# Decoder layer: cross-attention, clamped self-attention and a gated eight-expert feed-forward

A Trainium2 kernel in raw Bass, and a series of changes to it. Each change is traced through the code, then its result is given.

The kernel normalises `x`, runs cross-attention over key chunks picked from a table, then a self-attention with clamped scores, and then eight gated experts. Each of the five engine queues is written out as its own program, with loops over chunks `t`, batches `b`, score units `u` and experts `e`, and only semaphores order one queue against another. The weights that are split land in the eight tiles of `att_w`, are rounded into the four slots of `w_hi`, and the remainder goes into `w_lo`, so that the tensor engine adds three products per term. Counts on `att_hi_ok`, `att_lo_ok`, `hi_ok` and `lo_ok` say how many splits are finished, and `tile_mm` says how many expert tiles have been used. The eight PSUM banks listed in `banks` are shared by transposes, projections, scores and expert outputs.

## The inputs

The reference program's inputs, by name, type and shape:

~~~text
x: float32 [4, 128, 512]
ctx_1024: float32 [4, 2048, 512]
fside_BxS2_0: float32 [4, 2048]
mask_BxS2_bk0: bool [4, 2048]
L0_xattn_Wq_w: float32 [512, 512]
L0_xattn_Wq_b: float32 [512]
L0_xattn_Wkv_w: float32 [1024, 512]
L0_xattn_Wkv_b: float32 [1024]
L0_xattn_out_w: float32 [512, 512]
L0_xattn_out_b: float32 [512]
L0_attn_Wq: float32 [512, 512]
L0_attn_bq: float32 [512]
L0_attn_Wk: float32 [512, 512]
L0_attn_bk: float32 [512]
L0_attn_Wv: float32 [512, 512]
L0_attn_bv: float32 [512]
L0_attn_Wo: float32 [512, 512]
L0_attn_bo: float32 [512]
L0_ffn_gate_w: float32 [512, 8]
L0_ffn_w1: float32 [8, 512, 2048]
L0_ffn_w2: float32 [8, 2048, 512]
~~~

## The kernel

This version passes the check below. Parts that the changes do not touch are left out, as marked.

~~~python
from contextlib import ExitStack
import concourse.bass as bass
from concourse import mybir
ALU = mybir.AluOpType
ACT = mybir.ActivationFunctionType
AX = mybir.AxisListType
F32 = mybir.dt.float32
F32R = mybir.dt.float32r
BF16 = mybir.dt.bfloat16
I32 = mybir.dt.int32
U8 = mybir.dt.uint8
P = 128
B, T, D = 4, 128, 512
SK = 2048
H, DH = 16, 32
KC = D // P
NCH = SK // P
NJ = B * NCH
STRIPS = P // DH
E, F = 8, 2048
CAP = 2 * T // E
FC = F // P
NQ = F // D
SLOTS = 4
HV = DH + 1
MASKED = 1.0e30
EPS_LN = 1e-5
LO, HI = 1e-7, 1.0 - 1e-7
SCALE = DH ** -0.5
def decoder_layer(nc, x, ctx_t, key_bias, key_mask, wq, bq, wk, bk, wv, bv, wo, bo,
                  sq, sbq, sk, sbk, sv, sbv, so, sbo, gate, w1, w2, out):
    with ExitStack() as ctx:
        def sb(name, shape, dt=F32):
            return ctx.enter_context(nc.sbuf_tensor(name, shape, dt))
        def sem(name):
            return ctx.enter_context(nc.semaphore(name))
# ... lines 37 to 71 left out
        def early(name, shape, dt=F32):
            return attention.enter_context(nc.sbuf_tensor(name, shape, dt))
# ... lines 74 to 80 left out
        v_s = values.enter_context(nc.sbuf_tensor("v_s", [P, B, H, HV], F32))
# ... lines 82 to 87 left out
        def first(name, shape, dt=F32):
            return start.enter_context(nc.sbuf_tensor(name, shape, dt))
# ... lines 90 to 120 left out
        ps = ctx.enter_context(nc.psum_tensor("ps", [P, 4, 512], F32))
        pk = ctx.enter_context(nc.psum_tensor("pk", [P, 512], F32))
        pv = ctx.enter_context(nc.psum_tensor("pv", [P, 512], F32))
        po = ctx.enter_context(nc.psum_tensor("po", [P, 2, 512], F32))
        banks = [ps[:, 0], ps[:, 1], ps[:, 2], ps[:, 3], pk[:], pv[:], po[:, 0], po[:, 1]]
        logits = po[:, 1, 8 * HV:8 * HV + B * E]
        rows3 = nc.dram_tensor("rows3", [NJ, 3, P], BF16, kind="Internal").ap()
        in_mask, in_x, in_wk, in_wv, in_bo, in_sb, in_gate, in_cols = (sem(f"in_{n}") for n in (
            "mask", "x", "wk", "wv", "bo", "sb", "gate", "cols"))
        in_wq, in_wo, in_sq, in_sk, in_sv, in_so = (sem(f"in_{n}") for n in ("wq", "wo", "sq", "sk", "sv", "so"))
        att_hi_ok = sem("att_hi_ok"); att_lo_ok = sem("att_lo_ok")
        rows_out = sem("rows_out")
        consts = sem("consts")
        act_ok = sem("act_ok"); place_mm = sem("place_mm"); place_ok = sem("place_ok")
        pick_ok = sem("pick_ok"); table_mm = sem("table_mm"); table_ok = sem("table_ok"); rows_ok = sem("rows_ok")
        ctx_in = sem("ctx_in"); bias_in = sem("bias_in"); k_mm = sem("k_mm"); v_mm = sem("v_mm")
        k_out = sem("k_out"); v_out = sem("v_out"); s_mm = sem("s_mm"); q_staged = sem("q_staged")
        negm_ok = sem("negm_ok"); alpha_ok = sem("alpha_ok"); p_ok = sem("p_ok"); pt_mm = sem("pt_mm")
        pt_dve = sem("pt_dve"); pt_act = sem("pt_act"); pv_mm = sem("pv_mm"); summed = sem("summed")
        loop_dve = sem("loop_dve")
        var_ok = sem("var_ok"); rstd_ok = sem("rstd_ok")
        dchain = sem("dchain"); pchain = sem("pchain")
        normed = [sem(f"normed{i}") for i in range(5)]
        tr_mm = [sem(f"tr_mm{i}") for i in range(5)]
        tr_hi_ok = [sem(f"tr_hi_ok{i}") for i in range(5)]
# ... lines 146 to 155 left out
        xin_mm = sem("xin_mm"); xin_dve = sem("xin_dve"); xin_act = sem("xin_act")
        back_mm = sem("back_mm"); back_ok = sem("back_ok")
        raw_in = [sem(f"raw_in{i}") for i in range(2 * NQ)]
        hi_ok = sem("hi_ok"); lo_ok = sem("lo_ok")
        tile_mm = sem("tile_mm")
        x_now_ok = sem("x_now_ok"); xin_hi_ok = sem("xin_hi_ok"); xin_staged = sem("xin_staged"); back_staged = sem("back_staged")
        gelu_ok = sem("gelu_ok"); ht_mm = sem("ht_mm"); ht_hi_ok = sem("ht_hi_ok"); ht_lo_ok = sem("ht_lo_ok")
        y_ok = sem("y_ok"); y_hi_ok = sem("y_hi_ok"); y_lo_ok = sem("y_lo_ok"); sc_mm = sem("sc_mm")
        rounded_ok = sem("rounded_ok"); res_ok = sem("res_ok"); stored = sem("stored")
        SPLITS = ((wq_s, 0, in_wq), (wo_s, 2, in_wo), (sq_s, 3, in_sq), (sv_s, 1, in_sv), (sk_s, 0, in_sk), (so_s, 3, in_so))
        TURN_BANKS = [[0, 1, 2, 3], [4, 5, 6, 7], [4, 5, 6, 7], [4] * 4, [4] * 4]
        V2_BANKS = [0, 1, 2, 4]
        def turned(i, b):
            return banks[TURN_BANKS[i][b]].rearrange("p (k t) -> p k t", k=KC)
        def of_batch(tensor, b):
            return tensor[:, :, b * T:(b + 1) * T]
        def chunk_j(eng, t):
            return eng.value_load(table[0:1, bass.ds(t, 1)], min_val=0, max_val=NJ - 1)
        def chunk_b(eng, t):
            return eng.value_load(table[0:1, bass.ds(t + (NJ + 1), 1)], min_val=0, max_val=B - 1)
        def last_chunk(eng):
            eng.wait_ge(table_ok, 2)
            return eng.value_load(table[0:1, 2 * (NJ + 1):2 * (NJ + 1) + 1], min_val=B - 1, max_val=NJ - 1)
        def w_tile(e, i):
            if i < NQ:
                w = w1[bass.ds(e, 1), :, i * D:(i + 1) * D]
            else:
                w = w2[bass.ds(e, 1), (i - NQ) * D:(i - NQ + 1) * D, :]
            return w.rearrange("a (k p) n -> p (a k) n", p=P)
        def prime(eng, *sems):
            for s in sems:
                eng.sem_inc(s, 1)
        block = ctx.enter_context(nc.Block())
        @block.sync
        def _(sp):
# ... lines 191 to 196 left out
            sp.dma_start(bv_b[:], bv.partition_broadcast(P)).then_inc(in_cols, 16)
            sp.dma_start(wq_s, wq.rearrange("(k p) n -> p k n", p=P)).then_inc(in_wq, 16)
            def load_chunk(t):
                j = chunk_j(sp, t)
                sp.dma_start(ctx_s[:], ctx_t[bass.ds(j, 1)].rearrange("a p k n -> (a p) k n")).then_inc(ctx_in, 16)
            def load_bias(t):
                j = chunk_j(sp, t)
                sp.wait_ge(s_mm, t + 1)
                sp.dma_start(bias3[0:3, :], rows3[bass.ds(j, 1)].rearrange("a r n -> (a r) n")).then_inc(bias_in, 16)
            sp.wait_ge(rows_ok, 1)
            sp.dma_start(rows3, kb_3[:]).then_inc(rows_out, 16)
            last = last_chunk(sp)
            load_chunk(0)
            sp.dma_start(wv_s, wv.rearrange("(k p) n -> p k n", p=P)).then_inc(in_wv, 16)
            sp.wait_ge(rows_out, 16)
            sp.wait_ge(consts, 6)
            with sp.Fori(0, last) as t:
                load_bias(t)
                sp.wait_ge(v_mm, t + 2)
                load_chunk(t + 1)
            load_bias(last)
            sp.wait_ge(v_out, last + 1)
            sp.dma_start(bv_b[:], sbv.partition_broadcast(P)).then_inc(in_sb, 16)
            sp.dma_start(bo_b[:], sbo.partition_broadcast(P)).then_inc(in_sb, 16)
            sp.wait_ge(v_mm, last + 2)
            sp.wait_ge(att_lo_ok, 5)
            for i in range(2 * NQ):
                if i == 6:
                    sp.wait_ge(s2_mm, 2 * B)
                sp.dma_start(att_w[:, i], w_tile(0, i)).then_inc(raw_in[i], 16)
            sp.wait_ge(lo_ok, SLOTS)
            with sp.Fori(1, E) as e:
                for i in range(2 * NQ):
                    sp.wait_ge(lo_ok, e * 8 + (i - 7))
                    sp.dma_start(att_w[:, i], w_tile(e, i)).then_inc(raw_in[i], 16)
            for b in range(B):
                sp.wait_ge(res_ok, b + 1)
                sp.dma_start(out[b], x_s[:, b]).then_inc(stored, 16)
            sp.wait_ge(stored, 16 * B)
        @block.gpsimd
        def _(pool):
            g = nc.gpsimd
            def inverse_roots(n):
                for b in range(B):
                    pool.wait_ge(var_ok, n * B + b + 1)
                    g.tensor_tensor(rstd[:, b:b + 1], rstd[:, b:b + 1], minus_half[:, b:b + 1], ALU.pow).then_inc(rstd_ok, 1)
            g.memset(ident[:], 0.0).then_inc(pchain, 1)
# ... lines 244 to 250 left out
            g.iota(iota_s[:], pattern=[[1, CAP]], base=1, channel_multiplier=0,
                   allow_small_or_imprecise_dtypes=True).then_inc(consts, 1)
            pool.wait_ge(pchain, 4)
            g.affine_select(out=ident[:], in_=ident[:], compare_op=ALU.not_equal, fill=1.0, base=0,
                            pattern=[[-1, P]], channel_multiplier=1).then_inc(consts, 1)
# ... lines 256 to 264 left out
            last = last_chunk(pool)
            pool.wait_ge(q_out, 4)
            with pool.Fori(0, last + 1) as t:
                b = chunk_b(pool, t)
                pool.wait_ge(s_mm, t + 1)
                g.tensor_copy(q_now[:], qt[:, bass.ds(b, 1)].rearrange("p a k n -> p (a k) n")).then_inc(q_staged, 1)
            inverse_roots(1)
            for i in range(2):
                pool.wait_ge(att_lo_ok, 5 + i)
                g.memset(att_w[:, 6 + i], 0.0).then_inc(cleared, 1)
            inverse_roots(2)
            pool.wait_ge(o2_mm, B)
            for b in range(B):
                pool.wait_ge(norm_hi_ok, b + 1)
                if b:
                    pool.wait_ge(norm_lo_ok, b)
                g.tensor_tensor(norm_lo[:, b], norm[:, b], norm_hi[:, b], ALU.subtract).then_inc(norm_lo_ok, 1)
            pool.wait_ge(norm_lo_ok, B)
            pool.wait_ge(raw_in[3], 16)
            pool.wait_ge(lo_ok, 3)
            g.tensor_copy(w_hi[:, 3], att_w[:, 3]).then_inc(hi_ok, 1)
            pool.wait_ge(hi_ok, 4)
            g.tensor_tensor(w_lo[:, 3], att_w[:, 3], w_hi[:, 3], ALU.subtract).then_inc(lo_ok, 1)
            pool.wait_ge(lo_ok, 4)
            def stage_input(e):
                pool.wait_ge(tile_mm, e * 8 - 4)
                now = xin[:, :, bass.ds(e, 1)].rearrange("p k a n -> p (k a) n")
                g.tensor_copy(x_now[:], now).then_inc(x_now_ok, 1)
                g.tensor_copy(xin_hi[:], now).then_inc(x_now_ok, 1)
                pool.wait_ge(x_now_ok, e * 2)
                g.tensor_tensor(xin_lo[:], x_now[:], xin_hi[:], ALU.subtract).then_inc(xin_staged, 1)
            def stage_back(e):
                g.tensor_copy(back_now[:], back[:, bass.ds(e, 1), :].rearrange("p a n -> p (a n)")).then_inc(back_staged, 1)
            pool.wait_ge(back_ok, 4)
            stage_back(0)
            with pool.Fori(1, E) as e:
                stage_input(e)
                pool.wait_ge(sc_mm, e)
                stage_back(e)
        @block.scalar
        def _(act):
            a = nc.scalar
            prime(act, pt_act)
            def split_att(n):
                w, slot, landed = SPLITS[n]
                act.wait_ge(landed, 16)
                a.copy(w_hi[:, slot], w).then_inc(att_hi_ok, 1)
            def transposed(i, b):
                act.wait_ge(tr_mm[i], b + 1)
                a.copy(of_batch(tr_hi, b), turned(i, b)).then_inc(tr_hi_ok[i], 1)
            def k_evacuate(t):
                act.wait_ge(k_mm, t + 1)
                for c in range(KC):
                    ins = a.activation(kt_s[:, c], pk[:, c * P:(c + 1) * P], ACT.Identity, bias=cols[:, 1, c:c + 1])
                ins.then_inc(k_out, 1)
            def softmax_chunk(t, more):
# ... lines 321 to 330 left out
                act.wait_ge(pt_mm, 4 * t + 4)
                a.copy(big_b[:, 3 * KC:4 * KC].rearrange("p h k -> p (h k)"), ps[:, 3]).then_inc(pt_act, 1)
            last = last_chunk(act)
            split_att(0)
            act.dma_start(wo_s, wo.rearrange("(k p) n -> p k n", p=P)).then_inc(in_wo, 16)
            act.dma_start(bo_b[:], bo.partition_broadcast(P)).then_inc(in_bo, 16)
            for w, s, landed in ((sq, sq_s, in_sq), (sv, sv_s, in_sv), (sk, sk_s, in_sk), (so, so_s, in_so)):
# ... lines 338 to 348 left out
            with act.Fori(0, last) as t:
                softmax_chunk(t, True)
            softmax_chunk(last, False)
            for i in (1, 2):
                for b in range(B):
                    transposed(i, b)
            for c in range(KC):
                act.wait_ge(q2_mm, c + 1)
                a.activation(qt[:, :, c], banks[4 + c].rearrange("p (b t) -> p b t", b=B), ACT.Identity,
                             bias=cols[:, 2, c:c + 1]).then_inc(q2_act, 1)
            split_att(5)
            def split_first(i, used):
                act.wait_ge(raw_in[i], 16)
                act.wait_ge(used, KC)
                a.copy(w_hi[:, i], att_w[:, i]).then_inc(hi_ok, 1)
            def widen(b):
                act.wait_ge(q2_out, KC)
                act.wait_ge(cleared, min(b, 1) + 1)
                if b >= 2:
                    act.wait_ge(s2_mm, 2 * b - 2)
                for c in range(STRIPS):
                    r = slice(c * DH, (c + 1) * DH)
                    a.copy(q_wide[r, b % 2, c], qt[r, b]).then_inc(wide_ok, 1)
            for c in range(KC):
                act.wait_ge(k2_mm, c + 1)
                a.activation(kt2[:, :, c], ps[:, c].rearrange("p (b t) -> p b t", b=B), ACT.Identity,
                             bias=cols[:, 3, c:c + 1]).then_inc(q2_act, 1)
                if c == 1:
                    split_first(2, o_mm)
                else:
                    if c < 3:
                        widen(c // 2)
            split_first(0, k2_mm)
            def exps2(u):
                half = big_a if u % 2 == 0 else big_b
                act.wait_ge(s2_clamped, u + 1)
                if u >= 2:
                    act.wait_ge(pv2_mm, u - 1)
                a.activation(half[:, 8:16], half[:, 0:8], ACT.Exp).then_inc(e2_ok, 1)
            def gate_transposed(b):
                act.wait_ge(tr_mm[4], b + 1)
                a.copy(tr_gate[:, b], turned(4, b)).then_inc(tr_hi_ok[4], 1)
            exps2(0)
            exps2(1)
            widen(2)
            split_first(1, v2_mm)
            for u in range(2 * B):
                if u + 2 < 2 * B:
                    exps2(u + 2)
                if u == 1:
                    widen(3)
                if u == 2:
                    transposed(3, 0)
                if u == 3:
                    transposed(3, 1)
                if u == 5:
                    gate_transposed(0)
                    transposed(3, 2)
                if u == 6:
                    gate_transposed(1)
            transposed(3, B - 1)
            gate_transposed(2)
            for b in range(B):
                if b == B - 1:
                    gate_transposed(3)
                act.wait_ge(normed[4], b + 1)
                a.copy(norm_hi[:, b], norm[:, b]).then_inc(norm_hi_ok, 1)
            act.wait_ge(g_sub, 1)
            a.activation(gsm[:, 2], gsm[:, 1], ACT.Exp).then_inc(g_exp, 1)
            for i in range(4):
                c = 2 * i + 1
# ... lines 420 to 423 left out
            act.wait_ge(xin_act, 4)
            a.copy(xin_hi[:], xin[:, :, 0]).then_inc(xin_hi_ok, 1)
            def split_hi(e, i):
                act.wait_ge(raw_in[i], e * 16 + 16)
                act.wait_ge(tile_mm, e * 8 + (i - SLOTS + 1))
                a.copy(w_hi[:, i % SLOTS], att_w[:, i]).then_inc(hi_ok, 1)
            def gelu(e, q):
                act.wait_ge(tile_mm, e * 8 + (q + 1))
                if q >= 2 or not isinstance(e, int):
                    act.wait_ge(ht_mm, e * 4 + (q - 1))
                a.activation(h_s[:, q % 2], (pk, pv)[q % 2][:], ACT.Gelu_apprx_tanh).then_inc(gelu_ok, 1)
            def transposed_hi(e, q):
                act.wait_ge(ht_mm, e * 4 + (q + 1))
                a.copy(ht_hi[:, q * 4:q * 4 + 4].rearrange("p c n -> p (c n)"), po[:, 1]).then_inc(ht_hi_ok, 1)
            def expert(e, more):
                gelu(e, 0)
# ... lines 440 to 454 left out
                if not isinstance(e, int) or e > 0:
                    act.wait_ge(sc_mm, e)
                a.copy(y_hi[:], y_s[:]).then_inc(y_hi_ok, 1)
            expert(0, True)
            with act.Fori(1, E - 1) as e:
# ... lines 460 to 462 left out
        def _(dve):
# ... lines 464 to 466 left out
            def link(ins):
                ins.then_inc(dchain, 1)
                links[0] += 1
                dve.wait_ge(dchain, links[0])
            def statistics(b):
                link(v.bn_stats(stats[:, b], x_s[:, b]))
                link(v.bn_aggr(aggr[:, b], stats[:, b]))
                v.tensor_scalar(rstd[:, b:b + 1], aggr[:, b, 1:2], EPS_LN, None, ALU.add).then_inc(var_ok, 1)
            def normed_batch(i, b):
                ln_count[0] += 1
                dve.wait_ge(rstd_ok, ln_count[0])
                v.tensor_scalar(norm[:, b], x_s[:, b], aggr[:, b, 0:1], rstd[:, b:b + 1],
                                ALU.subtract, ALU.mult).then_inc(normed[i], 1)
            def transposed(i, b):
                dve.wait_ge(tr_hi_ok[i], b + 1)
                v.tensor_tensor(of_batch(tr_lo, b), turned(i, b), of_batch(tr_hi, b), ALU.subtract).then_inc(tr_lo_ok[i], 1)
            def split_att(n):
                w, slot, _ = SPLITS[n]
                dve.wait_ge(att_hi_ok, n + 1)
                v.tensor_tensor(w_lo[:, slot], w, w_hi[:, slot], ALU.subtract).then_inc(att_lo_ok, 1)
            def heads(ap):
                return ap.rearrange("p (g j d) -> p j g d", j=STRIPS, d=DH)
# ... lines 489 to 520 left out
            def v_evacuate(t):
                dve.wait_ge(v_mm, t + 2)
                v.tensor_tensor(v_s[:, 0].rearrange("p (j g) d -> p j g d", j=STRIPS)[:, :, :, 0:DH],
                                heads(pv[:]), heads(bv_b[:]), ALU.add).then_inc(v_out, 1)
# ... lines 525 to 540 left out
            def softmax_chunk(t, more):
# ... lines 542 to 549 left out
                v.tensor_scalar(negm[:], mnew[:], -1.0, None, ALU.mult).then_inc(negm_ok, 1)
                v.tensor_tensor(mdiff[:], rm, mnew[:], ALU.subtract).then_inc(negm_ok, 1)
                dve.wait_ge(negm_ok, 2 * t + 2)
                v.tensor_tensor(rm, mc[:], rm, ALU.max).then_inc(loop_dve, 1)
# ... lines 554 to 568 left out
            softmax_chunk(last, False)
            dve.wait_ge(summed, last + 2)
            link(v.tensor_scalar(norm_c[:], run_max[:], -0.1 * MASKED, None, ALU.is_gt))
            link(v.tensor_tensor(run_max[:], norm_c[:], state[:, :, :, DH], ALU.mult))
# ... lines 573 to 580 left out
            def cross_output(b):
                dve.wait_ge(o_mm, b + 1)
                link(v.tensor_tensor(x_s[:, b], x_s[:, b], ps[:, b], ALU.add))
                statistics(b)
# ... lines 585 to 593 left out
            def values_out(b):
                dst = v_s[:, b].rearrange("p (j g) d -> p j g d", j=STRIPS)[:, :, :, 0:DH]
                dve.wait_ge(v2_mm, b + 1)
                link(v.tensor_tensor(dst, heads(banks[V2_BANKS[b]]), heads(bv_b[:]), ALU.add))
                v.tensor_scalar(dst, dst, LO, HI, ALU.max, ALU.min).then_inc(v2_out, 1)
            dve.wait_ge(in_sb, 32)
            values_out(0)
            values_out(1)
            transposed(2, 3)
            values_out(2)
            for c in range(KC):
                dve.wait_ge(q2_act, c + 1)
                link(v.tensor_scalar(qt[:, :, c], qt[:, :, c], SCALE, LO, ALU.mult, ALU.max))
                v.tensor_scalar(qt[:, :, c], qt[:, :, c], HI, None, ALU.min).then_inc(q2_out, 1)
            def split_first(n, i):
                dve.wait_ge(hi_ok, n + 1)
                v.tensor_tensor(w_lo[:, i], att_w[:, i], w_hi[:, i], ALU.subtract).then_inc(lo_ok, 1)
            split_att(5)
            for c in range(KC):
                dve.wait_ge(q2_act, KC + c + 1)
                v.tensor_scalar(kt2[:, :, c], kt2[:, :, c], LO, HI, ALU.max, ALU.min).then_inc(k2_out, 1)
                if c == 1:
                    split_first(0, 2)
            values_out(B - 1)
            def clamp_scores(u):
                half = big_a if u % 2 == 0 else big_b
                dve.wait_ge(s2_mm, u + 1)
                if u >= 2:
                    dve.wait_ge(e2_ok, u - 1)
                v.tensor_scalar(half[:, 0:8].rearrange("p h k -> p (h k)"),
                                ps[:, 2 * (u % 2):2 * (u % 2) + 2].rearrange("p c n -> p (c n)"),
                                LO, HI, ALU.max, ALU.min).then_inc(s2_clamped, 1)
            def normalise(u):
                b, c = u // 2, u % 2
                o3 = po[:, c, 0:8 * HV].rearrange("p (h d) -> p h d", d=HV)
                dve.wait_ge(pv2_mm, u + 1)
                if u:
                    dve.wait_ge(pv2_out, u)
                link(v.reciprocal(mc[:, 0:8], o3[:, :, DH]))
                dst = heads(norm[:, b])[:, 2 * c:2 * c + 2]
                ins = v.tensor_tensor(dst, o3[:, :, 0:DH].rearrange("p (j g) d -> p j g d", j=2),
                                      mc[:, 0:8].rearrange("p (j g) -> p j g", j=2).unsqueeze(3).broadcast_to([P, 2, KC, DH]),
                                      ALU.mult)
                ins.then_inc(pv2_out, 1)
                if c == 1:
                    dve.wait_ge(pv2_out, u + 1)
                    v.tensor_scalar(norm[:, b], norm[:, b], LO, HI, ALU.max, ALU.min).then_inc(normed[3], 1)
            def self_bias(b):
                dve.wait_ge(o2_mm, b + 1)
                link(v.tensor_tensor(norm[:, b], pv[:], bo_b[:], ALU.add))
                v.tensor_scalar(norm[:, b], norm[:, b], LO, HI, ALU.max, ALU.min).then_inc(o2_out, 1)
            def self_residual(b):
                dve.wait_ge(o2_out, b + 1)
                link(v.tensor_tensor(x_s[:, b], x_s[:, b], norm[:, b], ALU.add))
                statistics(b)
            clamp_scores(0)
            clamp_scores(1)
            split_first(1, 0)
            for u in range(2 * B):
                normalise(u)
                if u == 7:
                    self_residual(2)
                if u + 2 < 2 * B:
                    clamp_scores(u + 2)
                if u == 2:
                    transposed(3, 0)
                if u in (3, 5):
                    b = u // 2 - 1
                    self_bias(b)
                    transposed(3, b + 1)
                    self_residual(b)
                    normed_batch(4, b)
                if u == 6:
                    self_bias(2)
                if u == 0:
                    split_first(2, 1)
            transposed(3, 3)
            normed_batch(4, 2)
            self_bias(3)
            self_residual(3)
            normed_batch(4, 3)
            def by_batch(i):
                return gsm[:, i].rearrange("p (b e) -> p b e", b=B)
            def wide(i):
                return gred[:, i].unsqueeze(2).broadcast_to([P, B, E])
            g_psum = logits[:].rearrange("p (b e) -> p b e", b=B)
            dve.wait_ge(g_mm, B)
            link(v.tensor_reduce(gred[:, 0], g_psum, AX.X, ALU.max))
            v.tensor_tensor(by_batch(1), g_psum, wide(0), ALU.subtract).then_inc(g_sub, 1)
            dve.wait_ge(g_exp, 1)
            link(v.tensor_reduce(gred[:, 1], by_batch(2), AX.X, ALU.add))
# ... lines 685 to 710 left out
            dve.wait_ge(xin_hi_ok, 1)
            v.tensor_tensor(xin_lo[:], xin[:, :, 0], xin_hi[:], ALU.subtract).then_inc(xin_staged, 1)
            for i in range(2):
                dve.wait_ge(back_mm, i + 1)
                v.tensor_reduce(gcol[:, 4 * i:4 * i + 4], (pk, pv)[i][:].rearrange("p (e t) -> p e t", e=4), AX.X, ALU.add).then_inc(back_ok, 1)
                v.tensor_scalar(back[:, 4 * i:4 * i + 4].rearrange("p e t -> p (e t)"), (pk, pv)[i][:], 0.0, None, ALU.is_gt).then_inc(back_ok, 1)
            def split_lo(e, i):
                dve.wait_ge(hi_ok, e * 8 + (i + 1))
                v.tensor_tensor(w_lo[:, i % SLOTS], att_w[:, i], w_hi[:, i % SLOTS], ALU.subtract).then_inc(lo_ok, 1)
            def transposed_lo(e, q):
                dve.wait_ge(ht_hi_ok, e * 4 + (q + 1))
                part = slice(q * 4, q * 4 + 4)
                v.tensor_tensor(ht_lo[:, part].rearrange("p c n -> p (c n)"), po[:, 1],
                                ht_hi[:, part].rearrange("p c n -> p (c n)"), ALU.subtract).then_inc(ht_lo_ok, 1)
            def expert(e, more):
                for q in range(NQ):
# ... lines 727 to 739 left out
                dve.wait_ge(y_hi_ok, e + 1)
                v.tensor_tensor(y_lo[:], y_s[:], y_hi[:], ALU.subtract).then_inc(y_lo_ok, 1)
            expert(0, True)
            with dve.Fori(1, E - 1) as e:
# ... lines 744 to 751 left out
        def _(pe):
            mm = nc.tensor.matmul
            def k_project(t):
                pe.wait_ge(ctx_in, t * 16 + 16)
                if not isinstance(t, int):
                    pe.wait_ge(k_out, t)
                for g in range(KC):
                    for k in range(KC):
                        ins = mm(pk[:, g * P:(g + 1) * P], wk_s[:, k, g * P:(g + 1) * P], ctx_s[:, k], start=k == 0, stop=k == KC - 1)
                ins.then_inc(k_mm, 1)
            def v_project(t, k):
                if k == 0 and not isinstance(t, int):
                    pe.wait_ge(v_out, t)
                ins = mm(pv[:], ctx_s[:, k], wv_s[:, k], start=k == 0, stop=k == KC - 1, skip_group_check=True)
                if k == KC - 1:
                    ins.then_inc(v_mm, 1)
            def turn_batch(i, b):
                pe.wait_ge(normed[i], b + 1)
                for k in range(KC):
                    ins = nc.tensor.transpose(turned(i, b)[:, k], norm[:, b, k * P:(k + 1) * P], ident[:])
                ins.then_inc(tr_mm[i], 1)
            def product(dst, pairs):
                for n, (l, r) in enumerate(pairs):
                    ins = mm(dst, l, r, start=n == 0, stop=n == len(pairs) - 1, skip_group_check=True)
                return ins
            def project_t(slot, dst, done):
                for g in range(KC):
                    cols_g = slice(g * P, (g + 1) * P)
                    product(dst[g], [(w[:, slot, k, cols_g], t[:, k]) for k in range(KC)
                                     for w, t in ((w_hi, tr_hi), (w_lo, tr_hi), (w_hi, tr_lo))]).then_inc(done, 1)
            def project(slot, b, dst, done):
                now = slice(b * T, (b + 1) * T)
                product(dst, [(t[:, k, now], w[:, slot, k]) for k in range(KC)
                              for w, t in ((w_hi, tr_hi), (w_lo, tr_hi), (w_hi, tr_lo))]).then_inc(done, 1)
            prime(pe, v_mm, s_mm)
            pe.wait_ge(consts, 11)
# ... lines 788 to 793 left out
            last = last_chunk(pe)
            def scores(t):
                pe.wait_ge(bias_in, t * 16 + 16)
                pe.wait_ge(q_staged, t + 1)
                pe.wait_ge(k_out, t + 1)
                pe.wait_ge(pt_dve, t * 3 + 1)
                pe.wait_ge(pt_act, t + 1)
                for c in range(STRIPS):
                    mm(ps[:, c].rearrange("p (g k) -> p g k", g=KC), ones3[:], bias3[:].unsqueeze(1).broadcast_to([P, KC, P]),
                       start=True, stop=False, skip_group_check=True)
                for g in range(KC):
                    for c in range(STRIPS):
                        r = slice(c * DH, (c + 1) * DH)
                        ins = mm(ps[:, c, g * P:(g + 1) * P], q_now[r, g], kt_s[r, g], start=False, stop=True, skip_group_check=True)
                ins.then_inc(s_mm, 1)
            def turn_probs(t, c):
                pe.wait_ge(p_ok, t * 4 + (c + 1))
                for g in range(KC):
                    ins = nc.tensor.transpose(ps[:, c, g * P:(g + 1) * P], big_a[:, c * KC + g], ident[:])
                ins.then_inc(pt_mm, 1)
            def values(t, c):
                if c == 0:
                    pe.wait_ge(v_out, t + 1)
                    pe.wait_ge(summed, t + 1)
                if c < 3:
                    pe.wait_ge(pt_dve, t * 3 + (c + 2))
                else:
                    pe.wait_ge(pt_act, t + 2)
                for h in range(c * KC, (c + 1) * KC):
                    ins = mm(po[:, h // 8, (h % 8) * HV:(h % 8 + 1) * HV], big_b[:, h], v_s[:, 0, h], start=True, stop=True)
                if c == 3:
                    ins.then_inc(pv_mm, 1)
            def chunk(t, more):
                scores(t)
                if more:
                    k_project(t + 1)
                for c in range(STRIPS):
                    if more:
                        v_project(t + 1, c)
                    turn_probs(t, c)
                    if c:
                        values(t, c - 1)
                values(t, STRIPS - 1)
# ... lines 837 to 839 left out
            k_project(0)
            pe.wait_ge(tr_lo_ok[0], B)
            pe.wait_ge(att_lo_ok, 1)
            project_t(0, banks[0:4], q_mm)
            pe.wait_ge(in_wv, 16)
            for k in range(KC):
                v_project(0, k)
            pe.wait_ge(q_out, 4)
            with pe.Fori(0, last) as t:
                chunk(t, True)
            chunk(last, False)
            for b in range(B):
                turn_batch(1, b)
            def cross_project(b):
                pe.wait_ge(tr_lo_ok[1], b + 1)
                project(2, b, banks[b], o_mm)
            def values_project(b):
                pe.wait_ge(tr_lo_ok[2], b + 1)
                project(1, b, banks[V2_BANKS[b]], v2_mm)
            pe.wait_ge(tr_lo_ok[1], B)
            cross_project(0)
            cross_project(1)
            cross_project(2)
            turn_batch(2, 0)
            cross_project(3)
            pe.wait_ge(att_lo_ok, 5)
            turn_batch(2, 1)
            values_project(0)
            turn_batch(2, 2)
            values_project(1)
            turn_batch(2, 3)
            values_project(2)
            pe.wait_ge(tr_lo_ok[2], B)
            project_t(3, banks[4:8], q2_mm)
            pe.wait_ge(v2_out, B - 1)
            project_t(0, banks[0:4], k2_mm)
            pe.wait_ge(q2_act, 1)
            values_project(3)
            def waits_scores2(u):
                pe.wait_ge(wide_ok, 4 * (u // 2 + 1))
                if u == 0:
                    pe.wait_ge(q2_out, KC)
                    pe.wait_ge(k2_out, KC)
                if u >= 2:
                    pe.wait_ge(s2_clamped, u - 1)
            def waits_values2(u):
                pe.wait_ge(e2_ok, u + 1)
                if u == 0:
                    pe.wait_ge(v2_out, B)
                if u >= 2:
                    pe.wait_ge(pv2_out, u - 1)
            def score2(u, n):
                b, g, c = u // 2, n // 2, 2 * (u % 2) + n % 2
                return mm(ps[:, c, g * P:(g + 1) * P], kt2[:, b, g], q_wide[:, b % 2, c, g], start=True, stop=True)
            def value2(u, n):
                b, c = u // 2, u % 2
                half = big_a if c == 0 else big_b
                return mm(po[:, c, n * HV:(n + 1) * HV], half[:, 8 + n], v_s[:, b, 8 * c + n], start=True, stop=True)
            def unit(u):
                waits_values2(u)
                more = u + 2 < 2 * B
                if more:
                    waits_scores2(u + 2)
                for n in range(8):
                    if more:
                        ins = score2(u + 2, n)
                        if n == 7:
                            ins.then_inc(s2_mm, 1)
                    ins = value2(u, n)
                ins.then_inc(pv2_mm, 1)
            def out_project(b):
                pe.wait_ge(tr_lo_ok[3], b + 1)
                pe.wait_ge(att_lo_ok, 6)
                if b:
                    pe.wait_ge(o2_out, b)
                project(3, b, pv[:], o2_mm)
            def turn_out(b):
                if b == 1:
                    pe.wait_ge(tr_lo_ok[3], 1)
                if b >= 2:
                    pe.wait_ge(tr_hi_ok[4], b - 1)
                turn_batch(3, b)
            def turn_gate(b):
                pe.wait_ge(tr_lo_ok[3], min(b + 2, B))
                if b == B - 1:
                    pe.wait_ge(tr_hi_ok[4], b)
                turn_batch(4, b)
            def gate_project(b, u):
                pe.wait_ge(tr_hi_ok[4], b + 1)
                pe.wait_ge(pv2_out, u)
                for k in range(KC):
                    ins = mm(logits[:, b * E:(b + 1) * E], tr_gate[:, b, k], gate_s[:, k], start=k == 0, stop=k == KC - 1)
                ins.then_inc(g_mm, 1)
# ... lines 933 to 982 left out
            def passes(dst, left_hi, left_lo, slot, q, start):
                terms = [(l[:, c], r[:, slot, c - q]) for c in range(q, q + KC)
                         for l, r in ((left_hi, w_hi), (left_hi, w_lo), (left_lo, w_hi))]
                for i, (l, r) in enumerate(terms):
                    ins = mm(dst, l, r, start=start and i == 0, stop=i == len(terms) - 1, skip_group_check=True)
                return ins
            def hidden(e, q):
                if q == 0:
                    pe.wait_ge(xin_staged, e + 1)
                pe.wait_ge(lo_ok, SLOTS if isinstance(e, int) and e == 0 else e * 8 + (q + 1))
                if q >= 2 or not isinstance(e, int):
                    pe.wait_ge(gelu_ok, e * 4 + (q - 1))
                passes((pk, pv)[q % 2][:], xin_hi, xin_lo, q % SLOTS, 0, True).then_inc(tile_mm, 1)
            def turn(e, q):
                pe.wait_ge(gelu_ok, e * 4 + (q + 1))
                if q or not isinstance(e, int):
                    pe.wait_ge(ht_lo_ok, e * 4 + q)
                for c in range(KC):
                    ins = nc.tensor.transpose(po[:, 1, c * P:(c + 1) * P], h_s[:, q % 2, c * P:(c + 1) * P], ident[:])
                ins.then_inc(ht_mm, 1)
            def expert_out(e, q):
                pe.wait_ge(lo_ok, e * 8 + (NQ + q + 1))
                pe.wait_ge(ht_lo_ok, e * 4 + (q + 1))
                if q == 0 and not isinstance(e, int):
                    pe.wait_ge(y_ok, e)
                passes(po[:, 0], ht_hi, ht_lo, q % SLOTS, q * KC, q == 0).then_inc(tile_mm, 1)
            def scatter(e):
                pe.wait_ge(back_staged, e + 1)
                pe.wait_ge(y_lo_ok, e + 1)
                first = isinstance(e, int) and e == 0
                for b in range(B):
                    r = slice(b * CAP, (b + 1) * CAP)
                    for y in (y_hi, y_lo):
                        ins = mm(ps[:, b], back_now[r], y[r], start=first and y is y_hi, stop=False, skip_group_check=True)
                ins.then_inc(sc_mm, 1)
# ... lines 1018 to 1036 left out
_INS = ["x", "ctx_t", "key_bias", "key_mask", "wq", "bq", "wk", "bk", "wv", "bv", "wo", "bo",
        "sq", "sbq", "sk", "sbk", "sv", "sbv", "so", "sbo", "gate", "w1", "w2"]
def kernel(**inputs):
# ... lines 1040 to 1043 left out
    def columns(v):
        return v.reshape(KC, P).T
# ... lines 1046 to 1063 left out
    for name in _INS:
        v = np.ascontiguousarray(laid[name])
        arrays[f"in_{name}"] = v
        args.append(nc.dram_tensor(f"in_{name}", v.shape, mybir.dt.from_np(v.dtype), kind="ExternalInput").ap())
    args.append(nc.dram_tensor("out", (B, T, D), F32, kind="ExternalOutput").ap())
# ... lines 1069 to 1072 left out
~~~

## The check

Each version is built for the chip and then run in the instruction-level simulator with its race detector on. The run must end, and the outputs must be finite and agree with the reference within bounds. A version can fail by a data race (a PSUM bank conflict among them), a semaphore race, a deadlock, NaN or inf, wrong values, a read of memory that it has not written, or a refusal by the build. The simulator fills memory that was never written with NaN and refuses most reads of bytes that still belong to an earlier tile.

## Change 1, to the kernel above

~~~diff
--- before.py
+++ after.py
@@ -165,6 +165,7 @@
         SPLITS = ((wq_s, 0, in_wq), (wo_s, 2, in_wo), (sq_s, 3, in_sq), (sv_s, 1, in_sv), (sk_s, 0, in_sk), (so_s, 3, in_so))
         TURN_BANKS = [[0, 1, 2, 3], [4, 5, 6, 7], [4, 5, 6, 7], [4] * 4, [4] * 4]
         V2_BANKS = [0, 1, 2, 4]
+        SPLIT_AT = (0, 1, 4)
         def turned(i, b):
             return banks[TURN_BANKS[i][b]].rearrange("p (k t) -> p k t", k=KC)
         def of_batch(tensor, b):
@@ -224,7 +225,6 @@
                 if i == 6:
                     sp.wait_ge(s2_mm, 2 * B)
                 sp.dma_start(att_w[:, i], w_tile(0, i)).then_inc(raw_in[i], 16)
-            sp.wait_ge(lo_ok, SLOTS)
             with sp.Fori(1, E) as e:
                 for i in range(2 * NQ):
                     sp.wait_ge(lo_ok, e * 8 + (i - 7))
@@ -373,12 +373,12 @@
                 act.wait_ge(k2_mm, c + 1)
                 a.activation(kt2[:, :, c], ps[:, c].rearrange("p (b t) -> p b t", b=B), ACT.Identity,
                              bias=cols[:, 3, c:c + 1]).then_inc(q2_act, 1)
-                if c == 1:
-                    split_first(2, o_mm)
-                else:
-                    if c < 3:
-                        widen(c // 2)
-            split_first(0, k2_mm)
+                if c in (0, 2):
+                    widen(c // 2)
+            def split_first(i, used):
+                act.wait_ge(raw_in[i], 16)
+                act.wait_ge(used, KC)
+                a.copy(w_hi[:, i], att_w[:, i]).then_inc(hi_ok, 1)
             def exps2(u):
                 half = big_a if u % 2 == 0 else big_b
                 act.wait_ge(s2_clamped, u + 1)
@@ -391,7 +391,6 @@
             exps2(0)
             exps2(1)
             widen(2)
-            split_first(1, v2_mm)
             for u in range(2 * B):
                 if u + 2 < 2 * B:
                     exps2(u + 2)
@@ -406,7 +405,11 @@
                     transposed(3, 2)
                 if u == 6:
                     gate_transposed(1)
+                if u in SPLIT_AT:
+                    i = SPLIT_AT.index(u)
+                    split_first(i, (k2_mm, v2_mm, o_mm)[i])
             transposed(3, B - 1)
+            split_first(3, o2_mm)
             gate_transposed(2)
             for b in range(B):
                 if b == B - 1:
@@ -605,15 +608,10 @@
                 dve.wait_ge(q2_act, c + 1)
                 link(v.tensor_scalar(qt[:, :, c], qt[:, :, c], SCALE, LO, ALU.mult, ALU.max))
                 v.tensor_scalar(qt[:, :, c], qt[:, :, c], HI, None, ALU.min).then_inc(q2_out, 1)
-            def split_first(n, i):
-                dve.wait_ge(hi_ok, n + 1)
-                v.tensor_tensor(w_lo[:, i], att_w[:, i], w_hi[:, i], ALU.subtract).then_inc(lo_ok, 1)
             split_att(5)
             for c in range(KC):
                 dve.wait_ge(q2_act, KC + c + 1)
                 v.tensor_scalar(kt2[:, :, c], kt2[:, :, c], LO, HI, ALU.max, ALU.min).then_inc(k2_out, 1)
-                if c == 1:
-                    split_first(0, 2)
             values_out(B - 1)
             def clamp_scores(u):
                 half = big_a if u % 2 == 0 else big_b
@@ -646,9 +644,11 @@
                 dve.wait_ge(o2_out, b + 1)
                 link(v.tensor_tensor(x_s[:, b], x_s[:, b], norm[:, b], ALU.add))
                 statistics(b)
+            def split_first(i):
+                dve.wait_ge(hi_ok, i + 1)
+                v.tensor_tensor(w_lo[:, i], att_w[:, i], w_hi[:, i], ALU.subtract).then_inc(lo_ok, 1)
             clamp_scores(0)
             clamp_scores(1)
-            split_first(1, 0)
             for u in range(2 * B):
                 normalise(u)
                 if u == 7:
@@ -665,13 +665,14 @@
                     normed_batch(4, b)
                 if u == 6:
                     self_bias(2)
-                if u == 0:
-                    split_first(2, 1)
+                if u in SPLIT_AT:
+                    split_first(SPLIT_AT.index(u))
             transposed(3, 3)
             normed_batch(4, 2)
             self_bias(3)
             self_residual(3)
             normed_batch(4, 3)
+            split_first(3)
             def by_batch(i):
                 return gsm[:, i].rearrange("p (b e) -> p b e", b=B)
             def wide(i):
@@ -989,7 +990,7 @@
             def hidden(e, q):
                 if q == 0:
                     pe.wait_ge(xin_staged, e + 1)
-                pe.wait_ge(lo_ok, SLOTS if isinstance(e, int) and e == 0 else e * 8 + (q + 1))
+                pe.wait_ge(lo_ok, e * 8 + (q + 1))
                 if q >= 2 or not isinstance(e, int):
                     pe.wait_ge(gelu_ok, e * 4 + (q - 1))
                 passes((pk, pv)[q % 2][:], xin_hi, xin_lo, q % SLOTS, 0, True).then_inc(tile_mm, 1)
~~~

The change reorders the first expert's splits on ACT and DVE to slots 0 to 3, adds slot 3 there, lowers `hidden`'s `lo_ok` thresholds and drops the sync queue's `SLOTS` wait. Two things are to be checked: whether slot 3 of `w_hi` and `w_lo` has one writer at a time, and whether each `hi_ok` and `lo_ok` count identifies one finished split.

Pool's block is untouched: it waits for `raw_in[3]` at 16 and `lo_ok` at 3, then copies `att_w[:, 3]` into `w_hi[:, 3]`. ACT's `split_first(3, o2_mm)` copies the same tile into the same slot, and the vector queue subtracts it. Slot 3 has two writers, and `lo_ok` reaches 4 from the vector queue's four splits without Pool.

The sync queue at `e` = 1, `i` = 3 waits for `lo_ok` at 8 + (3 - 7) = 4. It then loads the next expert's tile into `att_w[:, 3]`, taking `raw_in[3]` from 16 to 32. Pool's thresholds of 16 and 3 hold before, during and after that load. Pool reaches its copy behind `norm_hi_ok`, which ACT raises after its own slot 3 copy. Nothing orders Pool's read against the load, so it is a data race on `att_w`.

The counts are a second fault. Four slots now give five `hi_ok` increments, so `split_lo(0, 4)`, waiting for 5, can be released by Pool. That increment follows Pool's copy, so the racing read is met first.

Verdict: it fails with a data race.

Result: the version failed with a data race.

~~~text
RaceCondition: Single-core race (core 0)
READ(att_w) without proper synchronization with prior op WRITE(att_w) that updates raw_in3 to 32, but this READ only waited on raw_in3 >= 16. The prior op is SDMA packets on HWDGE queue of SP (qSPDynamicHW) engines 0,1,2,3,4,5,6,7,8,9,10,11,12,13,14,15 (#47 on engine 0).
Prior Instruction I-215 :  SP DMACopy out=[dt.float32@att_w_set+6144:[[16384, 128], [512, 4], [1, 512]], R64[SP_bcreg0_lo:SP_bcreg0_hi]] in=[dt.float32@in_w1_set:R[SP_tmp_213][[2048, 128], [262144, 4], [1, 512]], R64[SP_bcreg0_lo:SP_bcreg0_hi]] queue=qSPDynamicHW mode=Copy oob_is_err=True cce_op=AluOpType.bypass single_packet=False ant_dge_precooked=True  update:S[raw_in3]+=16
[cut]
~~~

## Change 2, to the kernel above

This one passes the check and is taken as given; a later change starts from it.

~~~diff
--- before.py
+++ after.py
@@ -165,6 +165,7 @@
         SPLITS = ((wq_s, 0, in_wq), (wo_s, 2, in_wo), (sq_s, 3, in_sq), (sv_s, 1, in_sv), (sk_s, 0, in_sk), (so_s, 3, in_so))
         TURN_BANKS = [[0, 1, 2, 3], [4, 5, 6, 7], [4, 5, 6, 7], [4] * 4, [4] * 4]
         V2_BANKS = [0, 1, 2, 4]
+        SPLIT_AT = (0, 1, 4)
         def turned(i, b):
             return banks[TURN_BANKS[i][b]].rearrange("p (k t) -> p k t", k=KC)
         def of_batch(tensor, b):
@@ -280,12 +281,6 @@
                     pool.wait_ge(norm_lo_ok, b)
                 g.tensor_tensor(norm_lo[:, b], norm[:, b], norm_hi[:, b], ALU.subtract).then_inc(norm_lo_ok, 1)
             pool.wait_ge(norm_lo_ok, B)
-            pool.wait_ge(raw_in[3], 16)
-            pool.wait_ge(lo_ok, 3)
-            g.tensor_copy(w_hi[:, 3], att_w[:, 3]).then_inc(hi_ok, 1)
-            pool.wait_ge(hi_ok, 4)
-            g.tensor_tensor(w_lo[:, 3], att_w[:, 3], w_hi[:, 3], ALU.subtract).then_inc(lo_ok, 1)
-            pool.wait_ge(lo_ok, 4)
             def stage_input(e):
                 pool.wait_ge(tile_mm, e * 8 - 4)
                 now = xin[:, :, bass.ds(e, 1)].rearrange("p k a n -> p (k a) n")
@@ -357,10 +352,6 @@
                 a.activation(qt[:, :, c], banks[4 + c].rearrange("p (b t) -> p b t", b=B), ACT.Identity,
                              bias=cols[:, 2, c:c + 1]).then_inc(q2_act, 1)
             split_att(5)
-            def split_first(i, used):
-                act.wait_ge(raw_in[i], 16)
-                act.wait_ge(used, KC)
-                a.copy(w_hi[:, i], att_w[:, i]).then_inc(hi_ok, 1)
             def widen(b):
                 act.wait_ge(q2_out, KC)
                 act.wait_ge(cleared, min(b, 1) + 1)
@@ -373,12 +364,12 @@
                 act.wait_ge(k2_mm, c + 1)
                 a.activation(kt2[:, :, c], ps[:, c].rearrange("p (b t) -> p b t", b=B), ACT.Identity,
                              bias=cols[:, 3, c:c + 1]).then_inc(q2_act, 1)
-                if c == 1:
-                    split_first(2, o_mm)
-                else:
-                    if c < 3:
-                        widen(c // 2)
-            split_first(0, k2_mm)
+                if c in (0, 2):
+                    widen(c // 2)
+            def split_first(i, used):
+                act.wait_ge(raw_in[i], 16)
+                act.wait_ge(used, KC)
+                a.copy(w_hi[:, i], att_w[:, i]).then_inc(hi_ok, 1)
             def exps2(u):
                 half = big_a if u % 2 == 0 else big_b
                 act.wait_ge(s2_clamped, u + 1)
@@ -391,7 +382,6 @@
             exps2(0)
             exps2(1)
             widen(2)
-            split_first(1, v2_mm)
             for u in range(2 * B):
                 if u + 2 < 2 * B:
                     exps2(u + 2)
@@ -406,7 +396,11 @@
                     transposed(3, 2)
                 if u == 6:
                     gate_transposed(1)
+                if u in SPLIT_AT:
+                    i = SPLIT_AT.index(u)
+                    split_first(i, (k2_mm, v2_mm, o_mm)[i])
             transposed(3, B - 1)
+            split_first(3, o2_mm)
             gate_transposed(2)
             for b in range(B):
                 if b == B - 1:
@@ -605,15 +599,10 @@
                 dve.wait_ge(q2_act, c + 1)
                 link(v.tensor_scalar(qt[:, :, c], qt[:, :, c], SCALE, LO, ALU.mult, ALU.max))
                 v.tensor_scalar(qt[:, :, c], qt[:, :, c], HI, None, ALU.min).then_inc(q2_out, 1)
-            def split_first(n, i):
-                dve.wait_ge(hi_ok, n + 1)
-                v.tensor_tensor(w_lo[:, i], att_w[:, i], w_hi[:, i], ALU.subtract).then_inc(lo_ok, 1)
             split_att(5)
             for c in range(KC):
                 dve.wait_ge(q2_act, KC + c + 1)
                 v.tensor_scalar(kt2[:, :, c], kt2[:, :, c], LO, HI, ALU.max, ALU.min).then_inc(k2_out, 1)
-                if c == 1:
-                    split_first(0, 2)
             values_out(B - 1)
             def clamp_scores(u):
                 half = big_a if u % 2 == 0 else big_b
@@ -646,9 +635,11 @@
                 dve.wait_ge(o2_out, b + 1)
                 link(v.tensor_tensor(x_s[:, b], x_s[:, b], norm[:, b], ALU.add))
                 statistics(b)
+            def split_first(i):
+                dve.wait_ge(hi_ok, i + 1)
+                v.tensor_tensor(w_lo[:, i], att_w[:, i], w_hi[:, i], ALU.subtract).then_inc(lo_ok, 1)
             clamp_scores(0)
             clamp_scores(1)
-            split_first(1, 0)
             for u in range(2 * B):
                 normalise(u)
                 if u == 7:
@@ -665,13 +656,14 @@
                     normed_batch(4, b)
                 if u == 6:
                     self_bias(2)
-                if u == 0:
-                    split_first(2, 1)
+                if u in SPLIT_AT:
+                    split_first(SPLIT_AT.index(u))
             transposed(3, 3)
             normed_batch(4, 2)
             self_bias(3)
             self_residual(3)
             normed_batch(4, 3)
+            split_first(3)
             def by_batch(i):
                 return gsm[:, i].rearrange("p (b e) -> p b e", b=B)
             def wide(i):
@@ -989,7 +981,7 @@
             def hidden(e, q):
                 if q == 0:
                     pe.wait_ge(xin_staged, e + 1)
-                pe.wait_ge(lo_ok, SLOTS if isinstance(e, int) and e == 0 else e * 8 + (q + 1))
+                pe.wait_ge(lo_ok, e * 8 + (q + 1))
                 if q >= 2 or not isinstance(e, int):
                     pe.wait_ge(gelu_ok, e * 4 + (q - 1))
                 passes((pk, pv)[q % 2][:], xin_hi, xin_lo, q % SLOTS, 0, True).then_inc(tile_mm, 1)
~~~

## Change 3, to the kernel above

~~~diff
--- before.py
+++ after.py
@@ -224,7 +224,6 @@
                 if i == 6:
                     sp.wait_ge(s2_mm, 2 * B)
                 sp.dma_start(att_w[:, i], w_tile(0, i)).then_inc(raw_in[i], 16)
-            sp.wait_ge(lo_ok, SLOTS)
             with sp.Fori(1, E) as e:
                 for i in range(2 * NQ):
                     sp.wait_ge(lo_ok, e * 8 + (i - 7))
~~~

The change removes the sync queue's `lo_ok` wait for `SLOTS` ahead of the loop that loads later experts' tiles. Two things are to be checked: whether `att_w[:, 0]` is reloaded only after slot 0's copy and subtract have read it, with the first splits in the order 2, 0, 1, 3, and whether `att_w[:, 3]` is reloaded only after Pool's split has read it.

At `e` = 1, `i` = 0 the sync queue waits for `lo_ok` at 8 + (0 - 7) = 1, and the first increment belongs to slot 2. Slot 0 is the second and slot 1 the third, so this threshold alone does not cover `att_w[:, 0]`. But the queue has already passed `sp.wait_ge(s2_mm, 2 * B)`, a count of 8.

The eighth score unit is issued in `unit(5)` behind `waits_scores2(7)`, which needs `s2_clamped` at 6. That is `clamp_scores(5)`, called at `u` = 3 of the vector loop. `split_first(1, 0)` stands before the loop and `split_first(2, 1)` at `u == 0`. The Trainium skill's PSUM page calls VectorE's queue strict FIFO, so all three subtracts are done, each having waited for its copy through `hi_ok`. Tiles 0, 1 and 2 are free.

For `att_w[:, 3]` the threshold is 4. `split_lo(0, 4)` cannot supply it: it needs `hi_ok` at 5, hence `split_hi(0, 4)`, `tile_mm` at 1 and `hidden(0, 0)`, which waits for `SLOTS`. The fourth increment is Pool's subtract, which follows its copy.

Verdict: it passes the check.

Result: the version passed the check.

## Change 4, on top of change 2

~~~diff
--- before.py
+++ after.py
@@ -225,7 +225,6 @@
                 if i == 6:
                     sp.wait_ge(s2_mm, 2 * B)
                 sp.dma_start(att_w[:, i], w_tile(0, i)).then_inc(raw_in[i], 16)
-            sp.wait_ge(lo_ok, SLOTS)
             with sp.Fori(1, E) as e:
                 for i in range(2 * NQ):
                     sp.wait_ge(lo_ok, e * 8 + (i - 7))
@@ -599,6 +598,9 @@
                 dve.wait_ge(q2_act, c + 1)
                 link(v.tensor_scalar(qt[:, :, c], qt[:, :, c], SCALE, LO, ALU.mult, ALU.max))
                 v.tensor_scalar(qt[:, :, c], qt[:, :, c], HI, None, ALU.min).then_inc(q2_out, 1)
+            def split_first(n, i):
+                dve.wait_ge(hi_ok, n + 1)
+                v.tensor_tensor(w_lo[:, i], att_w[:, i], w_hi[:, i], ALU.subtract).then_inc(lo_ok, 1)
             split_att(5)
             for c in range(KC):
                 dve.wait_ge(q2_act, KC + c + 1)
~~~

The change removes the sync queue's `lo_ok` wait for `SLOTS` before the expert loop and adds a two-argument `split_first` on the vector queue. Two things are to be checked: whether each `lo_ok` threshold in the loop's first pass implies that the `att_w` tile about to be reloaded has been split, and whether every vector-queue `split_first` call resolves to the definition matching its arguments.

In the version it starts from, ACT alone raises `hi_ok` for the first splits, in the order of slots 0, 1, 2, 3. The vector queue's `split_first(i)` waits for `hi_ok` at i + 1, subtracts tile i and adds one to `lo_ok`. At `e` = 1 the sync queue waits for 8 + (i - 7) = i + 1 before it reloads tile i. So 1 means tile 0 was copied and subtracted, and 4 means the same for tile 3. Tiles 4 to 7 need 5 to 8, which `split_lo(0, i)` supplies behind `hi_ok` at i + 1. ACT's copies also waited for `raw_in[i]` at 16, so a tile's first load has landed before its second starts.

The added `split_first(n, i)` is a Python definition and issues nothing. Between it and `def split_first(i)` stand `split_att(5)`, the `kt2` loop, `values_out(B - 1)` and helper definitions, none of which calls it. The later definition rebinds the name before `split_first(SPLIT_AT.index(u))` and `split_first(3)`, so both pass one argument to the one-argument form. ACT's helper of that name is local to another function.

Verdict: it passes the check.

Result: the version passed the check.
